# A change to a kernel

A Trainium2 kernel in raw Bass. Each change is traced through the code before it is run; then its result is given, and at the end why.

## The kernel

This version passes the check below. Parts that the changes do not touch are left out, as marked.

~~~python
from contextlib import ExitStack
import math
import numpy as np
import concourse.bass as bass
from concourse import mybir
P = 128
CHUNKS = 5
SUBS = 5
GROUP = P * CHUNKS
STEP = GROUP * SUBS
SLOTS = CHUNKS * SUBS
WIDE = 250
HALF = 7
ROW0 = 132
PARTS = 3
W0 = PARTS * P + 4
W1C = PARTS * P
EPS = 1e-5
SLOPE = 0.01
BANK = 512
STEPS = (50, 54, 57)
GROUPS = STEPS[0]
HEAD = GROUPS * P
TAIL_EDGE = 283264
RSUBS = 5
HOTS = 3
DEEP = 5
LAGS = 11
SIGMA = 5.0
TAIL_SIGMA = 4.0
MOST = 2
CENTRE = 98
VISITS_AT_ONCE = {1: 8, 2: 6}
AT_ONCE = 4
CHECKED_TO = 12
SOONER = (0, 3, 0)
BUILD_BANKS = (0, 1, 5)
LATE_BANKS = (4, 5)
FIRST_DUE = 150
EMPTY = 9
LATE = 2
ALU = mybir.AluOpType
ACT = mybir.ActivationFunctionType
AX = mybir.AxisListType
# ... lines 45 to 49 left out
def visits_of(a, n, n_nodes, n_edges, sigma=SIGMA):
    e = n_edges * (math.sqrt(min(a + n, n_nodes) / n_nodes) - math.sqrt(a / n_nodes))
    return math.ceil((e + sigma * math.sqrt(e)) / P)
def plan_batches(n_nodes, n_edges):
# ... lines 54 to 66 left out
    for n in reversed(ns):
        vs = [visits_of(a, n, n_nodes, n_edges)]
        for count in ((8, 28, 32, 60) if a == 0 else (P // 2, P // 2) if vs[0] * P > 384 else (P,)):
            batches.append((a, n, [visits_of(a + i * n, n, n_nodes, n_edges) for i in range(count)]))
            a += count * n
    for first, last in zip(STEPS, STEPS[1:]):
        for g in range(first, last, 2):
            batches.append((g * P, 2, [visits_of(g * P + i * 2, 2, n_nodes, n_edges) for i in range(P if g + 1 < last else P // 2)]))
    return batches
def plan_units(batches):
    units = []
    for k, (a, n, vs) in enumerate(batches):
        i = 0
        while i < len(vs):
            m = 1
            while i + m < len(vs) and (m + 1) * n <= AT_ONCE and (a + i * n) // P == (a + (i + m + 1) * n - 1) // P:
                m += 1
            units.append((k, i, m))
            i += m
    return units
def plan_hots(batches):
    hots = []
    for k, (a, n, vs) in enumerate(batches):
        b, most, deep = 0, VISITS_AT_ONCE[n], max(vs)
        while b < len(vs):
            v, m = vs[b], 1
            if v >= most:
                for j in range(0, v, most):
                    hots.append((k, b, 1, j, min(most, v - j)))
            else:
                while b + m < len(vs) and vs[b + m] == v and (v in (1, deep)) and (m + 1) * v <= most:
                    m += 1
                hots.append((k, b, m, 0, v))
            b += m
    return hots
def thirds(n, k):
    return (n + 2 - k) // 3
def program(nc, x, src, dst, W1, b1, Ws0, Wn0, c0, Ws1, Wn1, c1, out, n_nodes):
# ... lines 105 to 134 left out
    assert all(len(unit_groups[q]) == 1 and unit_groups[q][0] < CHECKED_TO for q in checked)
    visits_in = [sum(unit_visits[q] for q in units_of[g]) for g in range(STEPS[2])]
    starts_at = [int(a) for a in np.cumsum([0] + visits_in)]
    hots = plan_hots(batches)
    hots_to = [int(a) for a in np.cumsum([m * n for _, _, m, _, n in hots])]
# ... lines 140 to 143 left out
    assert all(batches[f[0]][1] == 2 for f in hots[hots_in[0]:])
    tails = tiles - GROUPS
    tail_visits = [visits_of((GROUPS + i) * P, P, n_nodes, n_edges, TAIL_SIGMA) for i in range(tails)]
    deepest_tail = max(tail_visits)
    subs = []
    for i, v in enumerate(tail_visits):
        m = -(-v // CHUNKS)
        at = [v * j // m for j in range(m + 1)]
        subs += [(i, a, b - a) for a, b in zip(at, at[1:])]
    subs_of = [[u for u, s in enumerate(subs) if s[0] == i] for i in range(tails)]
    n_subs = len(subs)
    tails_of = [tiles - n for n in STEPS]
    first_sub = [subs_of[STEPS[nth] - GROUPS][0] for nth in range(3)]
    steps_before = [sum(STEPS[:nth]) for nth in range(4)]
    tails_before = [sum(tails_of[:nth]) for nth in range(4)]
    subs_before = [sum(n_subs - f for f in first_sub[:nth]) for nth in range(4)]
    gathered_to, so_far = [], [0] * RSUBS
    for nth in range(3):
        for u in range(first_sub[nth], n_subs):
            m = subs_before[nth] + u - first_sub[nth]
            so_far[m % RSUBS] += subs[u][2]
            gathered_to.append(so_far[m % RSUBS])
    built_in = [{}, dict(zip((12, 23, 34, 45), range(STEPS[0], STEPS[1]))), dict(zip((14, 28, 42), range(STEPS[1], STEPS[2])))]
    due_at, tail_at, dense_at, order, rank_at, places = [], [], [], [], [], []
    for nth in range(3):
        steps = STEPS[nth]
        before_sub = [sum(n * max(1.0, 18 / tail_visits[i]) for i, _, n in subs[first_sub[nth]:u]) for u in range(n_subs)]
        due_at.append([int(FIRST_DUE + (steps * tiles - 8 - FIRST_DUE) * before_sub[u] / before_sub[-1]) for u in range(n_subs)])
        ends_at = {due_at[nth][subs_of[i][-1]] // tiles if nth else i + steps - tails_of[0]: i for i in range(steps - GROUPS, tails_of[0])}
        assert len(ends_at) == tails_of[nth] and min(ends_at) >= 2
        tail_at.append([ends_at.get(s) for s in range(steps)])
        if nth == 0:
            dense_at.append(list(range(steps)))
        else:
            kept = iter(dense_at[-1][:-3:-1] + dense_at[-1][:-2])
            dense_at.append([built_in[nth][s] if s in built_in[nth] else next(kept) for s in range(steps)])
        places.append(2 * steps + EMPTY)
        tile_at = [t for s in range(steps) for t in (dense_at[nth][s], None if tail_at[nth][s] is None else GROUPS + tail_at[nth][s])]
        tile_at[-2:-2] = [None] * EMPTY
        order.append([t for t in tile_at if t is not None])
        rank_at.append([None if t is None else order[nth].index(t) for t in tile_at])
    loads_to, stores_to, so_far = {}, {}, [[0, 0], [GROUPS // 2, GROUPS // 2]]
    for nth in range(1, 3):
        for s in range(2, STEPS[nth]):
            k = (s + nth) % 2
            if s in built_in[nth]:
                so_far[1][k] += nth == 1
                stores_to[built_in[nth][s]] = so_far[1][k]
            else:
                so_far[0][k] += 1
                loads_to[nth, s] = so_far[0][k]
    assert all(len(o) == tiles for o in order) and (n_edges - TAIL_EDGE) % P == 0
    table0 = nc.dram_tensor("table0", [rows, ROW0], F32).ap()
    table1 = nc.dram_tensor("table1", [rows, 2 * P], F32).ap()
    table2 = nc.dram_tensor("table2", [rows, 2 * P], F32).ap()
    hidden = nc.dram_tensor("hidden", [rows, P], F32).ap()
    parts0 = nc.dram_tensor("parts0", [rows, W0], BF16).ap()
    parts1 = nc.dram_tensor("parts1", [rows, W1C], BF16).ap()
    parts2 = nc.dram_tensor("parts2", [rows, W1C], BF16).ap()
    counts = nc.dram_tensor("counts", [STEPS[1], P, tiles * P], BF16).ap()
    records = nc.dram_tensor("records", [n_edges + pad, 2], F32).ap()
    ends_d = nc.dram_tensor("ends_d", [rows + 1], F32).ap()
    tail_d = [nc.dram_tensor(f"tail_d{k}", [n_edges - TAIL_EDGE + P * deepest_tail], I32).ap() for k in range(2)]
    tables = (table0, table1, table2)
    parts_of = (parts0, parts1, parts2)
    with ExitStack() as ctx:
        def sb(name, shape, dt=F32):
            return ctx.enter_context(nc.sbuf_tensor(name, shape, dt))
        def sem(name):
            return ctx.enter_context(nc.semaphore(name))
        C_COLS = tiles * P // 2
        XP_COLS = tiles * W0 // 2
        A_X = 2 * C_COLS
        A_RING = A_X + XP_COLS
        A_L = A_RING + RSUBS * CHUNKS * W0 // 2
        L_COLS = 4436
        A_K = A_L + L_COLS
        HOT_LOW = max(VISITS_AT_ONCE.values()) * P // 2
        HOT_COLS = HOT_LOW + max(n * m for n, m in VISITS_AT_ONCE.items()) * tiles // 2
        TAIL_COLS = tails * deepest_tail
        K_COLS = 4 * key_cols + keys // 2 + P // 2 + HOTS * HOT_COLS + P + 1280 + 2 * TAIL_COLS + RSUBS * CHUNKS * P // 2
        arena_cols = A_K + K_COLS
        arena = sb("arena", [P, arena_cols])
        def view(at, *shape, dt=F32, p=P):
            n = int(np.prod(shape))
            a = arena[0:p, at:at + (n if dt in (F32, I32) else (n + 1) // 2)]
            if dt != F32:
                a = a.bitcast(dt)[:, 0:n]
            names = "abcd"[:len(shape)]
            return a.rearrange(f"p ({' '.join(names)}) -> p {' '.join(names)}", **dict(zip(names, shape)))
# ... lines 234 to 263 left out
        S = view(at, RSUBS * CHUNKS, P, dt=BF16)
# ... lines 265 to 273 left out
        A_HOT = at
# ... lines 275 to 279 left out
        A_LAND = at
# ... lines 281 to 287 left out
        X = view(0, tiles, P)
# ... lines 289 to 302 left out
        def part(*shape, dt=F32, p=P):
            a = view(place[0], *shape, dt=dt, p=p)
            n = int(np.prod(shape))
            place[0] += n if dt in (F32, I32) else (n + 1) // 2
            return a
# ... lines 308 to 328 left out
        SPLIT_AT = 9 * HALF
# ... lines 330 to 343 left out
        ps = ctx.enter_context(nc.psum_tensor("ps", [P, 8, BANK], F32))
        def bank(k, a, b, p=P):
            return ps[0:p, k, a:b]
# ... lines 347 to 382 left out
        s_tailin = sem("s_tailin")
        s_tailcast = sem("s_tailcast")
        s_tailps = sem("s_tailps")
        s_tailrel = sem("s_tailrel")
        s_parts0 = sem("s_parts0")
        s_gather = [sem(f"s_gather{s}") for s in range(RSUBS)]
        s_S = sem("s_S")
        s_tail = sem("s_tail")
        s_ownA = sem("s_ownA")
        s_summed = sem("s_summed")
        s_c = [sem(f"s_c{k}") for k in range(2)]
        s_xp = [sem(f"s_xp{k}") for k in range(halves)]
        s_xfree = sem("s_xfree")
        s_agg = sem("s_agg")
        s_free = sem("s_free")
        s_aggt = sem("s_aggt")
        s_freet = sem("s_freet")
        s_tin = [sem(f"s_tin{k}") for k in range(DEEP)]
        s_xin = [sem(f"s_xin{k}") for k in range(DEEP)]
        s_chain = sem("s_chain")
        s_u = sem("s_u")
        s_ups = sem("s_ups")
        s_uT = sem("s_uT")
        s_w1 = sem("s_w1")
        s_w1free = sem("s_w1free")
        s_x1 = sem("s_x1")
        s_x1st = [sem(f"s_x1st{k}") for k in range(3)]
        s_var = sem("s_var")
        s_std = sem("s_std")
        s_shift = sem("s_shift")
        s_h = sem("s_h")
# ... lines 414 to 420 left out
        def load_flag(eng, k):
            eng.wait_ge(s_flag, k + 1)
            return eng.value_load(flags_i[0:1, k:k + 1], min_val=0, max_val=1)
        def tile_rows(t, table, width, count=HALF):
            return table[t * P:(t + count) * P, 0:width].rearrange("(t p) f -> p t f", p=P)
        def fed(nth, r):
            return nth * tiles + r
        def fed_x(nth, r):
            return (nth // 2) * tiles + r
        def at(nth, p):
            return rank_at[nth][p] if 0 <= p < places[nth] else None
        def ticks_of(nth, s):
            return range(2 * s, 2 * s + 2 if s < STEPS[nth] - 1 else places[nth])
        def unit_bank(q):
            return BUILD_BANKS[q % 3] if unit_groups[q][0] < GROUPS else LATE_BANKS[q % 2]
        def w1_bank(j):
            return bank(7, 2 * P, 3 * P) if j < 2 * GROUPS - 2 else bank(5, 0, P)
        def stage_of(nth, s):
            return (s + nth) % 2
        def stored(k, n):
            return 32 * thirds(n, k)
        def products_after(g, w):
            if g == 0 or w < 5:
                return 0
            return min(tiles, tiles * (w - 4) // max(1, visits_in[g] - 7))
        def hot_at(w):
            return next((i for i in range(len(hots)) if hots_to[i] - hots[i][2] * hots[i][4] >= w), len(hots))
        def during(w):
            return min(hot_at(w + 1) - 1 + HOTS, hots_in[0] - 1)
        def in_slot(g, part):
            return starts_at[g] + int(visits_in[g] * part)
        sub_after, ready_before, gather_at = {}, {}, {}
        take_before, settle_before, finish_before = {}, {}, {}
        for g in range(1, GROUPS):
            s = g - 1
            due = [] if tail_at[0][s] is None else subs_of[tail_at[0][s]]
            for e, n in enumerate(due):
                w = starts_at[g] + 14 + (visits_in[g] - 14) * e // len(due)
                sub_after.setdefault(w, []).append(n)
                ready_before.setdefault(hot_at(max(starts_at[g], w - 20)), []).append(n)
                gather_at.setdefault(max(starts_at[1], w - 40), []).append(n)
            for e in range(2):
                take_before.setdefault(during(starts_at[g] + 2 + 5 * e), []).append(2 * s + e)
                settle_before.setdefault(during(in_slot(g, 0.66 if e else 0.22)), []).append(2 * s + e)
                finish_before.setdefault(during(in_slot(g, 0.78 if e else 0.4)), []).append(2 * s + e)
        last_due = subs_of[tail_at[0][-1]]
        hots_before_batch = [next(i for i in range(len(hots)) if hots[i][0] == k) for k in range(n_batches)]
        key_before = {hots_before_batch[k] + min(5, sum(f[0] == k for f in hots) - 1): k + 1 for k in range(1, batches_to[0] - 1)}
        visit_at = [(q, b * batches[k][1] * tiles, j, batches[k][2][i + b]) for q, (k, i, m) in enumerate(units) for b in range(m) for j in range(batches[k][2][i + b])]
        hot_of = [(i, e) for i, (_, m, _, _, n) in enumerate([(f[0], f[2], 0, 0, f[4]) for f in hots]) for e in range(m * n)]
        CAST, TURN_DST, GET_DST, TURN_SRC, GET_SRC = 100, 180, 230, 260, 310
        turned = (10, 10, deepest_tail - 20)
        assert GET_SRC < visits_in[0] - 20 and tails * 10 <= BANK and 0 < turned[2] <= 10
        room_steps = sum(1 + sum(vs[i] != vs[i - 1] for i in range(1, len(vs))) for vs in [b[2] for b in batches] + [tail_visits])
        chunk_rank = [[max(order[nth].index(t) for t in range(c * HALF, (c + 1) * HALF)) for c in range(halves)] for nth in range(2)]
        chunk_order = [sorted(range(halves), key=lambda c: chunk_rank[nth][c]) for nth in range(2)]
        early = (halves - LATE) * HALF
        sequence = [(0, e) for e in range(early)] + [(1, e) for e in range(early // 2)] + [(0, e) for e in range(early, tiles)]
        sequence += [(1, e) for e in range(early // 2, tiles)] + [(s, e) for s in range(2, STEPS[2]) for e in range(tiles)]
        drain_after = ({10: [0], 18: [1], 26: [2], 50: [3, 4, 5], 58: [6], 66: [7]}, {18: [0, 1, 2], 26: [3], 34: [4]})
        last_ticks = [dict(zip((8, 28, 48, 62, 76, 82, 87, 91, 94, 96, 97), ticks_of(nth, STEPS[nth] - 1))) for nth in range(3)]
        ready_after = [[[] for _ in range(STEPS[nth])] for nth in range(3)]
        for nth in range(1, 3):
            for n in range(first_sub[nth] + RSUBS, n_subs):
                ready_after[nth][max(1, due_at[nth][n - RSUBS] // tiles)].append(n)
        turn_at = ({}, {240: batches_to[0], 436: batches_to[0] + 1}, {240: batches_to[1], 436: batches_to[1] + 1})
        turned_by = ({}, {2: batches_to[0], 4: batches_to[0] + 1}, {2: batches_to[1], 4: batches_to[1] + 1})
        assert batches_to == [n_batches - 4, n_batches - 2, n_batches] and len(last_ticks[0]) == EMPTY + 2 and at(1, 3) is None and at(2, 3) is None
        f_acc = view(0, max(rows, windows * WIDE))
        f_x = view(0, tiles, P)
# ... lines 491 to 535 left out
        F_PE, F_DVE, F_ACT, F_IN, F_ST = (5, 3, 1), (4, 2, 1), (5, 3, 0), (32, 16, 32), (32, 16, 16)
        def apart(eng):
            eng.sem_inc(s_apart[eng.engine])
        def gone(per, nth, t):
            return sum(per[:nth]) * tiles + per[nth] * t
        def start_general(eng):
            eng.sem_inc(s_fstart, 1)
            eng.wait_ge(s_fstart, 5)
        def general_sync(sp):
# ... lines 545 to 552 left out
            for nth in range(3):
                sp.wait_ge(s_fagg, nth + 1)
                for t in range(tiles):
                    rows_t = slice(t * P, (t + 1) * P)
                    if nth or t:
                        sp.wait_ge(s_fst, gone(F_ST, nth, t))
                    if nth == 0:
# ... lines 560 to 757 left out
        def _(sp):
# ... lines 759 to 793 left out
            def load_c(nth, s):
                k = stage_of(nth, s)
                sp.wait_ge(s_agg, steps_before[nth] + s - 1)
                if s - 2 in built_in[nth] and nth == 1:
                    sp.wait_ge(s_counts[k], 16 * stores_to[built_in[nth][s - 2]])
                sp.dma_start(stage[k].rearrange("p a n -> p (a n)"), counts[dense_at[nth][s]]).then_inc(s_c[k], 16)
            def load_tile(nth, r):
                n, m = fed(nth, r), fed_x(nth, r)
# ... lines 802 to 831 left out
            def load_next(nth, j):
                r = at(nth, j + 1)
                if j >= 1 and r is not None:
                    load_tile(nth, r)
            def load_first(nth):
                for p in range(2):
                    if at(nth, p) is not None:
                        load_tile(nth, at(nth, p))
            def load_ahead(nth, e):
                c = chunk_order[nth - 1][e]
                for k in range(3):
                    sp.wait_ge(s_pst[k], stored(k, (nth - 1) * tiles + chunk_rank[nth - 1][c] + 1))
                if e < halves - 1:
                    sp.wait_ge(s_xfree, (nth - 1) * (halves - 1) + e + 1)
                else:
                    sp.wait_ge(s_agg, steps_before[nth])
                sp.dma_start(Xp[:, c * HALF:(c + 1) * HALF, 0:W1C],
                             parts_of[nth][c * HALF * P:(c + 1) * HALF * P, :].rearrange("(t p) f -> p t f", p=P)).then_inc(s_xp[c], 16)
            def last_step(nth):
                for j in ticks_of(nth, STEPS[nth] - 1):
                    load_next(nth, j)
                for e in range(halves):
                    load_ahead(nth + 1, e)
            sp.wait_ge(s_recd, 32)
            sp.wait_ge(s_taild, 4 * 16)
            with sp.If(load_flag(sp, 0)):
# ... lines 858 to 872 left out
                for k in range(2):
                    sp.wait_ge(s_counts[k], 16 * (GROUPS // 2))
                for nth in range(1, 3):
                    for k in range(3):
# ... lines 877 to 920 left out
            def lows(k):
                m, deep = len(batches[k][2]), deepest[k]
                if k >= 2:
                    act.wait_ge(s_hot, hots_before_batch[k - 1])
                act.wait_ge(s_recps, k + 1)
                act.activation(low[:, k % 2, 0:deep * m, :].rearrange("p (b j) e -> p b j e", b=m),
                               bank(6, 0, deep * m).rearrange("p (j b) -> p b j", b=m).unsqueeze(3).to_broadcast([P, m, deep, 2]), ACT.Copy).then_inc(s_low, 1)
            def evict(q, k):
                a, b = unit_nodes[q]
                g = unit_groups[q][0]
                act.wait_ge(s_visit, visits_to[q])
                check = dict(accum_out=csum[:, checked.index(q):checked.index(q) + 1]) if q in checked else {}
                with nc.allow_low_precision(reason="whole numbers up to 256 are exact"):
                    act.activation(stage[k][:, :, a - g * P:b - g * P],
                                   ps[:, unit_bank(q), 0:(b - a) * tiles].rearrange("p (n a) -> p a n", n=b - a),
                                   ACT.Copy, **check).then_inc(s_evict, 1)
            def products_out(nth, j):
                r = at(nth, j - 9 + SOONER[nth])
                if r is not None and nth < 2:
                    n = nth * tiles + r
                    act.wait_ge(s_y, n + 1)
                    if n >= 3:
                        act.wait_ge(s_pst[n % 3], 32 * (n // 3))
                    act.activation(split[:, n % 3, 0:P], bank(7, 0, P), ACT.Copy)
                    act.activation(yS[:, n % 3, :], bank(7, 0, 2 * P), ACT.Copy).then_inc(s_yS, 1)
            def store_last(nth, j):
                r = at(nth, j - 4)
                if r is not None and nth == 0:
                    t = order[nth][r]
                    act.wait_ge(s_x1, r + 1)
                    act.dma_start(hidden[t * P:(t + 1) * P, :], x1[:, r % 3, :]).then_inc(s_x1st[r % 3], 16)
                r = at(nth, j - 10 + SOONER[nth])
                if r is not None and nth < 2:
                    n, t = nth * tiles + r, order[nth][r]
                    act.wait_ge(s_split, n + 1)
                    act.dma_start(parts_of[nth + 1][t * P:(t + 1) * P, :], split[:, n % 3, :]).then_inc(s_pst[n % 3], 16)
                    act.dma_start(tables[nth + 1][t * P:(t + 1) * P, P:2 * P], yS[:, n % 3, P:2 * P]).then_inc(s_pst[n % 3], 16)
# ... lines 958 to 971 left out
            def turned_u(nth, j):
                r = at(nth, j - 2)
                if r is not None and nth == 0:
                    act.wait_ge(s_ups, r + 1)
                    if r >= 2:
                        act.wait_ge(s_w1, r - 1)
                    act.activation(uT[:, r % 2, :], bank(4, 0, P), ACT.Copy).then_inc(s_uT, 1)
            def turned_h(nth, j):
                r = at(nth, j - 7 + SOONER[nth])
                if r is not None and nth < 2:
                    n = nth * tiles + r
                    act.wait_ge(s_hps, n + 1)
                    if n >= 2:
                        act.wait_ge(s_y, n - 1)
                    act.activation(hT[:, r % 2, :], bank(6, 0, P), ACT.Copy).then_inc(s_hT, 1)
            def deviation(nth, j):
                r = at(nth, j - 4)
                if r is not None and nth == 0:
                    act.wait_ge(s_var, r + 1)
                    if r >= 2:
                        act.wait_ge(s_shift, r - 1)
                    act.activation(tile_std[:, r % 2:r % 2 + 1], tile_mv[:, r % 2, 1:2], ACT.Sqrt, bias=eps_c[:, :]).then_inc(s_std, 1)
# ... lines 994 to 1040 left out
                def tick(nth, j):
                    if nth == 1 or j > 2 * GROUPS - 2:
                        store_last(nth, j - 1)
                    products_out(nth, j)
                    activate(nth, j)
                    turned_u(nth, j)
                    turned_h(nth, j)
                    deviation(nth, j)
# ... lines 1049 to 1068 left out
        def _(pool):
# ... lines 1070 to 1086 left out
            for t in range(tiles):
# ... lines 1088 to 1092 left out
                if t == 20:
                    done = 0
                    for k, (a, n, vs) in enumerate(batches):
                        pool.memset(room[:, k:k + 1], float(P * vs[0])).then_inc(s_room, 1)
                        done += 1
                        for i in range(1, len(vs)):
                            if vs[i] != vs[i - 1]:
# ... lines 1100 to 1102 left out
                                done += 1
                    pool.memset(tail_room, float(P * tail_visits[0])).then_inc(s_room, 1)
                    done += 1
                    for i in range(1, tails):
# ... lines 1107 to 1113 left out
            def land(k):
                pool.indirect_dma_start(landing[k][0:len(batches[k][2]), :, :].rearrange("p e k -> p (e k)"), None, records,
                                        bass.IndirectOffsetOnAxis(ap=first_edge[0:len(batches[k][2]), k:k + 1], axis=0)).then_inc(s_land[k % 3], 16)
            def gather(nth, n):
                m = subs_before[nth] + n - first_sub[nth]
                i, first, count = subs[n]
                if m >= RSUBS:
                    pool.wait_ge(s_tail, m - RSUBS + 1)
                for c in range(count):
                    pool.indirect_dma_start(ring[:, m % RSUBS * CHUNKS + c, 0:W0 if nth == 0 else W1C], None, parts_of[nth],
                                            bass.IndirectOffsetOnAxis(ap=tail_idx[:, i, first + c:first + c + 1], axis=0)).then_inc(s_gather[m % RSUBS], 16)
            with pool.If(load_flag(pool, 0)):
                pool.wait_ge(s_recd, 32)
# ... lines 1127 to 1159 left out
                for nth in range(1, 3):
# ... lines 1161 to 1163 left out
                    for k in range(3):
                        pool.wait_ge(s_pst[k], stored(k, nth * tiles))
                    for n in range(first_sub[nth], n_subs):
                        gather(nth, n)
            with pool.If(load_flag(pool, 1)):
                general_gpsimd(pool)
        @block.tensor
        def _(pe):
# ... lines 1172 to 1206 left out
            def turn_tail(part):
                chunk = 0
                for b, n in zip((2, 3, 7), turned):
                    for j in range(n):
                        t = pe.transpose(bank(b, j * tails, (j + 1) * tails), tail_f[0:tails, part, chunk * P:(chunk + 1) * P], ident[0:tails, 0:tails])
                        chunk += 1
                t.then_inc(s_tailps, 1)
            def subgroup(nth, n):
                m = subs_before[nth] + n - first_sub[nth]
                i, first, count = subs[n]
                i -= STEPS[nth] - GROUPS
                b, w = (3, W0) if nth == 0 else (2 + i % 2, W1C)
                if first == 0:
                    if nth == 0 and i:
                        pe.wait_ge(s_freet, i)
                    elif nth:
                        pe.wait_ge(s_free, GROUPS)
                        pe.wait_ge(s_freet, tails_before[nth] + i - 1)
                pe.wait_ge(s_S, m + 1)
                pe.wait_ge(s_gather[m % RSUBS], 16 * gathered_to[m])
                for c in range(count):
                    e = m % RSUBS * CHUNKS + c
                    t = pe.matmul(bank(b, 0, w), S[:, e, :], ring[:, e, 0:w], start=first + c == 0, stop=first + c == tail_visits[subs[n][0]] - 1, skip_group_check=True)
                t.then_inc(s_tail, 1)
                if first + count == tail_visits[subs[n][0]]:
                    pe.sem_inc(s_aggt, 1)
            w1_out, y_out = [0], [0]
            def w1_product(nth, j):
                r = at(nth, j - 3)
                if r is not None and nth == 0:
                    pe.wait_ge(s_uT, r + 1)
                    if r:
                        pe.wait_ge(s_w1free, r)
                    pe.wait_ge(s_yS, y_out[0])
                    pe.matmul(w1_bank(j), uT[:, r % 2, :], w_t[:, 0, :], start=True, stop=True).then_inc(s_w1, 1)
                    w1_out[0] = r + 1
            def small_products(nth, j):
                r = at(nth, j - 7 + SOONER[nth])
                if r is not None and nth < 2:
                    n = nth * tiles + r
                    pe.wait_ge(s_h, n + 1)
# ... lines 1248 to 1252 left out
                r = at(nth, j - 8 + SOONER[nth])
                if r is not None and nth < 2:
                    n = nth * tiles + r
                    pe.wait_ge(s_hT, n + 1)
# ... lines 1257 to 1262 left out
            def turn_u(nth, j):
                r = at(nth, j - 2)
                if r is not None and nth == 0:
                    pe.wait_ge(s_u, r + 1)
                    if r:
                        pe.wait_ge(s_uT, r)
                    pe.wait_ge(s_key, records_out[0])
                    pe.transpose(bank(4, 0, P), u[:, r % 2, :], ident[:, :]).then_inc(s_ups, 1)
                    turned_out[0] = r + 1
            def visit(w):
                q, c_0, j, v = visit_at[w]
                width = batches[units[q][0]][1] * tiles
                banks = 3 if unit_groups[q][0] < GROUPS else 2
                if w == visits_to[q] - unit_visits[q] and q >= banks:
                    pe.wait_ge(s_evict, evicts_to[q - banks])
                f, c = hot_of[w]
                if c == 0:
                    pe.wait_ge(s_hot, f + 1)
                pe.matmul(bank(unit_bank(q), c_0, c_0 + width), hot_low[f % HOTS][:, c * P:(c + 1) * P], hot_key[f % HOTS][:, c * width:(c + 1) * width],
                          start=j == 0, stop=j == v - 1, skip_group_check=True).then_inc(s_visit, 1)
            def product(nth, s, e):
# ... lines 1284 to 1314 left out
                if last and e in last_ticks[nth]:
                    turn_u(nth, last_ticks[nth][e])
                    w1_product(nth, last_ticks[nth][e])
                    small_products(nth, last_ticks[nth][e])
                elif not last and (nth == 0 or s >= 2):
                    if e == 20:
                        turn_u(nth, 2 * s)
# ... lines 1322 to 1329 left out
            with pe.If(load_flag(pe, 0)):
                turn_records(0)
                turn_records(1)
                seen = 0
                for g in range(GROUPS):
                    e = 0
                    for q in units_of[g]:
# ... lines 1337 to 1358 left out
                for e in range(tiles):
# ... lines 1360 to 1362 left out
                    product(0, GROUPS - 1, e)
                pe.wait_ge(s_evict, evicts_of[GROUPS - 1])
                for nth in range(1, 3):
                    n = first_sub[nth]
# ... lines 1367 to 1389 left out
        def _(dve):
            held = [0]
            def own(ins):
                held[0] += 1
                ins.then_inc(s_own, 1)
                dve.wait_ge(s_own, held[0])
# ... lines 1396 to 1421 left out
            def count_near(q):
                a, b = q * HALF, (q + 1) * HALF
                dve.wait_ge(s_neargot[q % 7], 16 * HALF * (q // 7 + 1))
                own(dve.tensor_tensor(below, near[q % 7], node_id[:, a:b].unsqueeze(2).to_broadcast([P, HALF, P]), ALU.is_le))
                dve.tensor_reduce(upto[:, a:b], below, AX.X, ALU.add).then_inc(s_counted, 1)
                dve.wait_ge(s_counted, q + 1)
            def statistics(q):
                for j in range(HALF):
                    d = dve.bn_stats(stats[:, j, :], X[:, q * HALF + j, :])
                own(d)
                for j in range(HALF):
                    d = dve.bn_aggr(mv[:, q * HALF + j, :], stats[:, j, :])
                own(d)
# ... lines 1435 to 1461 left out
            def scales(own, s_root_in, s_root):
                own(dve.tensor_scalar(root, deg, 1.0, None, ALU.max))
                own(dve.reciprocal(rdeg[:, :], root))
                dve.sem_inc(s_root_in, 1)
                dve.wait_ge(s_root, 1)
                own(dve.reciprocal(dinv[:, :], root))
# ... lines 1468 to 1475 left out
            scales(own, s_sqrt_in, s_sqrt)
            dve.sem_inc(s_sqrt_in, 1)
            own(dve.tensor_copy(dinv4[:, :, 0], dinv[:, :]))
            own(dve.tensor_tensor(dinv_rest, dinv[:, :], dinv4[:, :, 0], ALU.subtract))
# ... lines 1480 to 1485 left out
            def ownA(ins):
                heldA[0] += 1
                ins.then_inc(s_ownA, 1)
                dve.wait_ge(s_ownA, heldA[0])
            def keys_of(k):
                a, n, vs = batches[k]
                m, deep = len(vs), deepest[k]
                if k:
                    dve.wait_ge(s_key, k)
                if k >= 2:
                    dve.wait_ge(s_hot, hots_before_batch[k - 1])
                ownA(dve.tensor_scalar(block_key[:, 0:m], iota_w[:, 0:m], float(n * tiles), float(a * tiles + CENTRE), ALU.mult, ALU.add))
                dve.wait_ge(s_recps, k + 1)
                dve.tensor_tensor(key[:, k % 2, 0:deep * m, :].rearrange("p (b j) e -> p b j e", b=m),
                                  bank(4, 0, deep * m).rearrange("p (j b) -> p b j", b=m).unsqueeze(3).to_broadcast([P, m, deep, 2]),
                                  block_key[:, 0:m].unsqueeze(2).unsqueeze(3).to_broadcast([P, m, deep, 2]), ALU.subtract).then_inc(s_key, 1)
            def one_hots(f):
                k, b, m, j, n = hots[f]
                deep, width, visits = deepest[k], batches[k][1] * tiles, m * n
                c = b * deep + j
                at_c = slice(c, c + visits) if m == 1 or n == deep else slice(c, c + (m - 1) * deep + 1, deep)
                if hots[f - 1][0] != k or f == 0:
                    dve.wait_ge(s_key, k + 1)
                    dve.wait_ge(s_low, k + 1)
                if f >= HOTS:
                    dve.wait_ge(s_visit, hots_to[f - HOTS])
                dve.tensor_tensor(hot_low[f % HOTS][:, 0:visits * P].rearrange("p (v f e) -> p v f e", v=visits, e=2),
                                  low[:, k % 2, at_c, :].unsqueeze(2).to_broadcast([P, visits, P // 2, 2]),
                                  iota_l.rearrange("p (f e) -> p f e", e=2).unsqueeze(1).to_broadcast([P, visits, P // 2, 2]), ALU.is_equal)
                dve.tensor_tensor(hot_key[f % HOTS][:, 0:visits * width].rearrange("p (v f e) -> p v f e", v=visits, e=2),
                                  key[:, k % 2, at_c, :].unsqueeze(2).to_broadcast([P, visits, width // 2, 2]),
                                  iota_k[:, 0:width].rearrange("p (f e) -> p f e", e=2).unsqueeze(1).to_broadcast([P, visits, width // 2, 2]),
                                  ALU.is_equal).then_inc(s_hot, 1)
            def split_table(n):
                k, a, b = n % 2, n * HALF, (n + 1) * HALF
                dve.wait_ge(s_tout, n + 1)
                full = tout[:, k, :, 0:P]
                one, two, three = (Xp[:, a:b, j * P:(j + 1) * P] for j in range(PARTS))
                dve.tensor_copy(Xp[:, a:b, PARTS * P:W0], dinv4[:, a:b, :])
                ownA(dve.tensor_copy(one, full))
                ownA(dve.tensor_tensor(rest, full, one, ALU.subtract))
                ownA(dve.tensor_copy(two, rest))
                dve.tensor_tensor(three, rest, two, ALU.subtract).then_inc(s_split0, 1)
                dve.wait_ge(s_split0, n + 1)
            def ready(nth, n):
                m = subs_before[nth] + n - first_sub[nth]
                i, first, count = subs[n]
                e = m % RSUBS * CHUNKS
                if m >= RSUBS:
                    dve.wait_ge(s_tail, m - RSUBS + 1)
                dve.tensor_tensor(S[:, e:e + count, :].rearrange("p c (f e) -> p c f e", e=2),
                                  tail_rel[:, i, first:first + count, :].unsqueeze(2).to_broadcast([P, count, P // 2, 2]),
                                  iota_l.rearrange("p (f e) -> p f e", e=2).unsqueeze(1).to_broadcast([P, count, P // 2, 2]), ALU.is_equal).then_inc(s_S, 1)
            def tail_columns(part):
                dve.wait_ge(s_tailps, part + 1)
                if part == 0:
                    dve.wait_ge(s_key, sum(f <= hot_at(GET_DST) for f in key_before) + 2)
                    ownA(dve.tensor_scalar(block_key[:, 0:tails], iota_w[:, 0:tails], float(P), float(HEAD), ALU.mult, ALU.add))
                chunk = 0
# ... lines 1545 to 1555 left out
            def then(ins):
                chain[0] += 1
                ins.then_inc(s_chain, 1)
                dve.wait_ge(s_chain, chain[0])
            def take(nth, j):
                r = at(nth, j - 2)
                if r is None:
                    return
                t, n, e = order[nth][r], nth * tiles + r, r % 2
                i3, x3 = fed(nth, r), fed_x(nth, r)
                if t < STEPS[nth]:
                    s = dense_at[nth].index(t)
                    b = 2 if nth == 0 else s % 2
                    dve.wait_ge(s_agg, steps_before[nth] + s + 1)
                else:
                    i = t - STEPS[nth]
                    b = 3 if nth == 0 else 2 + i % 2
                    dve.wait_ge(s_aggt, tails_before[nth] + i + 1)
                if nth == 0:
                    dve.tensor_reduce(s0[:, t:t + 1], bank(b, PARTS * P, PARTS * P + 3), AX.X, ALU.add)
                if n:
                    dve.wait_ge(s_u, n)
                then(dve.tensor_reduce(agg, bank(b, 0, PARTS * P).rearrange("p (k f) -> p f k", k=PARTS), AX.X, ALU.add))
                dve.sem_inc(s_free if t < STEPS[nth] else s_freet, 1)
                dve.wait_ge(s_tin[i3 % DEEP], 16 * (i3 // DEEP + 1))
                if nth == 0 and r >= 2:
                    dve.wait_ge(s_ups, r - 1)
                if nth == 1 and r >= 2:
                    dve.wait_ge(s_h, n - 1)
                if nth == 2 and r >= 2:
                    dve.wait_ge(s_out[e], 16 * (r // 2))
                if nth == 0:
                    dve.tensor_tensor(s0b[:, t:t + 1], s0[:, t:t + 1], dinv[:, t:t + 1], ALU.mult)
                    dve.tensor_tensor(u[:, e, :], tin[:, i3 % DEEP, 0:P], agg, ALU.mult).then_inc(s_u, 1)
                elif nth == 1:
                    dve.scalar_tensor_tensor(u[:, e, :], agg, rdeg[:, t:t + 1], tin[:, i3 % DEEP, 0:P], ALU.mult, ALU.add).then_inc(s_u, 1)
                else:
                    then(dve.scalar_tensor_tensor(v, agg, rdeg[:, t:t + 1], tin[:, i3 % DEEP, 0:P], ALU.mult, ALU.add))
                    dve.wait_ge(s_xin[x3 % DEEP], 16 * (x3 // DEEP + 1))
                    dve.tensor_tensor(u[:, e, :], v, xin[:, x3 % DEEP, :], ALU.add).then_inc(s_u, 1)
            def settle(j):
                r = at(0, j - 4)
                if r is None:
                    return
                t, e = order[0][r], r % 2
                dve.wait_ge(s_w1, r + 1)
                then(dve.scalar_tensor_tensor(v, bias0[:, :], s0b[:, t:t + 1], w1_bank(j - 1), ALU.mult, ALU.add))
                dve.sem_inc(s_w1free, 1)
                then(dve.scalar_tensor_tensor(v, tin[:, r % DEEP, 0:P], s0[:, t:t + 1], v, ALU.mult, ALU.add))
                then(dve.scalar_tensor_tensor(v, v, SLOPE, v, ALU.mult, ALU.max))
                dve.wait_ge(s_xin[r % DEEP], 16 * (r // DEEP + 1))
                if r >= 3:
                    dve.wait_ge(s_x1st[r % 3], 16 * (r // 3))
                    dve.wait_ge(s_h, r - 2)
                dve.tensor_tensor(x1[:, r % 3, :], v, xin[:, r % DEEP, :], ALU.add).then_inc(s_x1, 1)
                dve.wait_ge(s_x1, r + 1)
                if r >= 2:
                    dve.wait_ge(s_std, r - 1)
                then(dve.bn_stats(stats[:, e, :], x1[:, r % 3, :]))
                dve.bn_aggr(tile_mv[:, e, :], stats[:, e, :]).then_inc(s_var, 1)
            def finish(j):
                r = at(0, j - 5)
                if r is None:
                    return
                e = r % 2
                dve.wait_ge(s_std, r + 1)
                if r >= 2:
                    dve.wait_ge(s_h, r - 1)
                then(dve.reciprocal(tile_rstd[:, e:e + 1], tile_std[:, e:e + 1]))
                dve.scalar_tensor_tensor(tile_shift[:, e:e + 1], tile_mv[:, e, 0:1], -1.0, tile_rstd[:, e:e + 1], ALU.mult, ALU.mult).then_inc(s_shift, 1)
            def split_tile(nth, j):
                r = at(nth, j - 10 + SOONER[nth])
                if r is None:
                    return
                n = nth * tiles + r
                dve.wait_ge(s_yS, n + 1)
                a, b, c = (split[:, n % 3, k * P:(k + 1) * P] for k in range(PARTS))
                dve.tensor_tensor(yS[:, n % 3, P:2 * P], yS[:, n % 3, P:2 * P], bias12[:, nth, :], ALU.add)
                then(dve.tensor_tensor(left, yS[:, n % 3, 0:P], a, ALU.subtract))
                then(dve.tensor_copy(b, left))
                dve.tensor_tensor(c, left, b, ALU.subtract).then_inc(s_split, 1)
                dve.wait_ge(s_split, n + 1)
            def tick(nth, j):
                if nth == 0:
                    settle(j)
                take(nth, j)
                if nth == 0:
                    finish(j)
                if nth < 2:
                    split_tile(nth, j)
            with dve.If(load_flag(dve, 0)):
                keys_of(0)
                keys_of(1)
                for n in range(halves):
                    split_table(n)
                dve.wait_ge(s_iotak, 1)
                for f in range(hots_in[0]):
                    if f in key_before:
                        keys_of(key_before[f])
                    if f == hot_at(CAST):
                        dve.wait_ge(s_tailin, 32)
                        ownA(dve.tensor_copy(tail_f[0:tails, 0, :], tail_in[0:tails, 0, :]))
                        dve.tensor_copy(tail_f[0:tails, 1, :], tail_in[0:tails, 1, :]).then_inc(s_tailcast, 1)
                    if f == hot_at(GET_DST):
                        tail_columns(0)
                    if f == hot_at(GET_SRC):
                        tail_columns(1)
                    for j in take_before.get(f, []):
                        take(0, j)
                    for n in ready_before.get(f, []):
                        ready(0, n)
                    for j in settle_before.get(f, []):
                        settle(j)
                    for j in finish_before.get(f, []):
                        finish(j)
                        split_tile(0, j)
                    if f == hot_at(starts_at[CHECKED_TO + 1]):
                        dve.wait_ge(s_evict, evicts_to[checked[-1]])
                        ownA(dve.tensor_reduce(worst[:, :], csum[:, :], AX.X, ALU.max))
                        dve.sem_inc(s_summed, 1)
                    one_hots(f)
                for n in last_due:
                    ready(0, n)
                for nth in range(3):
                    for s in range(GROUPS - 1 if nth == 0 else 0, STEPS[nth]):
                        for j in ticks_of(nth, s):
                            tick(nth, j)
                        if s in turned_by[nth]:
                            keys_of(turned_by[nth][s])
                        if s + 1 in built_in[nth]:
                            g = built_in[nth][s + 1]
                            for f in range(hot_at(starts_at[g]), hot_at(starts_at[g + 1])):
                                one_hots(f)
                        for n in ready_after[nth][s]:
                            ready(nth, n)
                    for j in range(places[nth], places[nth] + LAGS):
                        tick(nth, j)
                    for n in range(first_sub[nth + 1], first_sub[nth + 1] + RSUBS) if nth < 2 else []:
                        ready(nth + 1, n)
                dve.wait_ge(s_all, 2)
# ... lines 1696 to 1701 left out
_INS = ["x", "src", "dst", "L0_gnn_W1_w", "L0_gnn_W1_b", "L1_gnn_W_self0", "L1_gnn_W_neigh0", "L1_gnn_b0",
        "L1_gnn_W_self1", "L1_gnn_W_neigh1", "L1_gnn_b1"]
def kernel(**inputs):
# ... lines 1705 to 1711 left out
    for name in _INS:
# ... lines 1713 to 1716 left out
        args.append(nc.dram_tensor(f"in_{name}", a.shape, mybir.dt.from_np(a.dtype), kind="ExternalInput").ap())
    args.append(nc.dram_tensor("out", (rows, P), F32, kind="ExternalOutput").ap())
# ... lines 1719 to 1722 left out
~~~

## The check

Each version is built for the chip and then run in the instruction-level simulator with its race detector on. The run must end, and the outputs must be finite and agree with the reference within bounds. A version can fail by a data race, a semaphore race, a deadlock, NaN or inf, wrong values, a read of memory that it has not written, or a refusal by the build. The simulator fills memory that was never written with NaN and refuses most reads of bytes that still belong to an earlier tile.

## Change 1, to the kernel above

~~~diff
--- before.py
+++ after.py
@@ -178,7 +178,8 @@
             kept = iter(dense_at[-1][:-3:-1] + dense_at[-1][:-2])
             dense_at.append([built_in[nth][s] if s in built_in[nth] else next(kept) for s in range(steps)])
         places.append(2 * steps + EMPTY)
-        tile_at = [t for s in range(steps) for t in (dense_at[nth][s], None if tail_at[nth][s] is None else GROUPS + tail_at[nth][s])]
+        pairs = [(dense_at[nth][s], None if tail_at[nth][s] is None else GROUPS + tail_at[nth][s]) for s in range(steps)]
+        tile_at = [t for pair in pairs for t in (pair if nth else pair[::-1])]
         tile_at[-2:-2] = [None] * EMPTY
         order.append([t for t in tile_at if t is not None])
         rank_at.append([None if t is None else order[nth].index(t) for t in tile_at])
@@ -395,7 +396,6 @@
         s_xfree = sem("s_xfree")
         s_agg = sem("s_agg")
         s_free = sem("s_free")
-        s_aggt = sem("s_aggt")
         s_freet = sem("s_freet")
         s_tin = [sem(f"s_tin{k}") for k in range(DEEP)]
         s_xin = [sem(f"s_xin{k}") for k in range(DEEP)]
@@ -455,14 +455,15 @@
             s = g - 1
             due = [] if tail_at[0][s] is None else subs_of[tail_at[0][s]]
             for e, n in enumerate(due):
-                w = starts_at[g] + 14 + (visits_in[g] - 14) * e // len(due)
+                w = starts_at[g] + 1 + 2 * e if e < 2 else in_slot(g, 0.3 + 0.45 * (e - 2) / (len(due) - 3))
                 sub_after.setdefault(w, []).append(n)
-                ready_before.setdefault(hot_at(max(starts_at[g], w - 20)), []).append(n)
+                ready_before.setdefault(hot_at(max(starts_at[1], w - 20)), []).append(n)
                 gather_at.setdefault(max(starts_at[1], w - 40), []).append(n)
             for e in range(2):
-                take_before.setdefault(during(starts_at[g] + 2 + 5 * e), []).append(2 * s + e)
+                take_before.setdefault(during(starts_at[g] + 1 if e else in_slot(s, 0.85)), []).append(2 * s + e)
                 settle_before.setdefault(during(in_slot(g, 0.66 if e else 0.22)), []).append(2 * s + e)
                 finish_before.setdefault(during(in_slot(g, 0.78 if e else 0.4)), []).append(2 * s + e)
+        take_before.setdefault(during(in_slot(GROUPS - 1, 0.85)), []).append(2 * GROUPS - 2)
         last_due = subs_of[tail_at[0][-1]]
         hots_before_batch = [next(i for i in range(len(hots)) if hots[i][0] == k) for k in range(n_batches)]
         key_before = {hots_before_batch[k] + min(5, sum(f[0] == k for f in hots) - 1): k + 1 for k in range(1, batches_to[0] - 1)}
@@ -1228,8 +1229,6 @@
                     e = m % RSUBS * CHUNKS + c
                     t = pe.matmul(bank(b, 0, w), S[:, e, :], ring[:, e, 0:w], start=first + c == 0, stop=first + c == tail_visits[subs[n][0]] - 1, skip_group_check=True)
                 t.then_inc(s_tail, 1)
-                if first + count == tail_visits[subs[n][0]]:
-                    pe.sem_inc(s_aggt, 1)
             w1_out, y_out = [0], [0]
             def w1_product(nth, j):
                 r = at(nth, j - 3)
@@ -1570,7 +1569,7 @@
                 else:
                     i = t - STEPS[nth]
                     b = 3 if nth == 0 else 2 + i % 2
-                    dve.wait_ge(s_aggt, tails_before[nth] + i + 1)
+                    dve.wait_ge(s_tail, subs_before[nth] + subs_of[t - GROUPS][-1] - first_sub[nth] + 1)
                 if nth == 0:
                     dve.tensor_reduce(s0[:, t:t + 1], bank(b, PARTS * P, PARTS * P + 3), AX.X, ALU.add)
                 if n:
@@ -1638,7 +1637,8 @@
             def tick(nth, j):
                 if nth == 0:
                     settle(j)
-                take(nth, j)
+                if nth or j >= 2 * GROUPS:
+                    take(nth, j)
                 if nth == 0:
                     finish(j)
                 if nth < 2:
@@ -1676,6 +1676,7 @@
                     one_hots(f)
                 for n in last_due:
                     ready(0, n)
+                take(0, 2 * GROUPS - 1)
                 for nth in range(3):
                     for s in range(GROUPS - 1 if nth == 0 else 0, STEPS[nth]):
                         for j in ticks_of(nth, s):
~~~

### Trace

1. The hunks, in order.
- `tile_at`: for `nth == 0` each pair becomes (tail, dense). This alters `order[0]`, `rank_at[0]` and `at(0, p)`.
- `s_aggt` is no longer declared.
- The places `w` of the tail subgroups move. This touches `sub_after`, `ready_before` (floor now `starts_at[1]`), `gather_at`, bank 3, `S`, `ring`, `s_S`, `s_gather`, `s_tail` and `s_freet`.
- `take_before` moves: even ticks go to 0.85 of slot `s`, odd ticks to `starts_at[g] + 1`. Tick 98 is added.
- `pe.sem_inc(s_aggt, 1)` is removed from `subgroup`.
- `take` waits on `s_tail` for a tail tile.
- `tick` skips `take` for `nth == 0` and `j < 100`.
- `take(0, 99)` is added after the `last_due` readies.

2. Positions. `take(0, j)` handles position `j - 2`. Position 2s is now the tail tile of step s and position 2s+1 is dense tile s. `places[0]` is 109. Positions 98 to 106 are empty, 107 is the last tail and 108 is dense 49. `ends_at` for `nth == 0` is `i + 50 - tails`, at least 2, so positions 0 and 2 are empty. The assert tests only `at(1, 3)` and `at(2, 3)`, which keep the old order.

3. Is any take lost or doubled? `take_before` holds j = 0..97 from the loop and 98 from the added line, and 99 is called directly. `ticks_of(0, 49)` is `range(98, 109)`, followed by 109..119, and `take` runs there for j ≥ 100. Each j is taken once; positions 107 and 108 fall at j = 109 and 110.

4. The wait on `s_tail`. `t.then_inc(s_tail, 1)` sits on the last matmul of each subgroup. The wait value is m + 1 for the tile's last subgroup, with m formed as in `subgroup`; `subs[n][0]` equals `t - GROUPS`. The Trainium skill, "PSUM — Partial Sum Buffer", states that matmuls complete in program order and that an increment attached to the matmul fires on completion. The bank read is therefore ordered after all the tile's matmuls. The next tile's writes still wait on `s_freet`.

5. The divisor `len(due) - 3`. The assert `0 < turned[2] <= 10` puts `deepest_tail` in 21..30. `at(1, 3) is None` and `TAIL_EDGE` suggest the sizes. With `tiles = 98` (`CENTRE`, last tick 97), `tails` is 48. If `TAIL_EDGE` lies a little below `n_edges * sqrt(50/98)`, `n_edges` is about 400000; this size is inferred, as the lines are left out.
- First tail: 400000·(sqrt(51/98) − sqrt(50/98)) ≈ 2843, plus 4·53 gives 3056, so 24 visits and 5 subgroups.
- Last full tail: about 2050 + 181 = 2231, so 18 visits and 4 subgroups.
- `due` covers i = 0..46 only, since `last_due` takes tile 47, the possibly partial one.
The divisor is 2 or 1, never 0. With 5 subgroups the fractions are 0.3, 0.525 and 0.75; with 4 they are 0.3 and 0.75.

6. When each take runs on VectorE. In g = s+1, `take(0, 2s)` handles position 2s−2, the tail of step s−1. Its subgroups are issued in slot s, the last at 0.75 of it. The take is placed at `during(in_slot(s, 0.85))`. `take(0, 2s+1)` handles dense s−1, at `during(starts_at[s+1] + 1)`, close to the old place of that tile (`starts_at[g] + 2`).

7. Can the tail take block TensorE? `during(w)` is the hot that holds visit w plus `HOTS`. A take placed before `one_hots(f)` stops VectorE with hots up to f−1 built, so TensorE can run through the hot of w and two more. The last subgroup is issued at 0.75, which is before 0.85. Its `ready` sits at `hot_at(w - 20)`, earlier in the VectorE stream. The wait on `s_tail` can be met.

8. The first subgroup of the next tile is at `starts_at[g] + 1` and waits `s_freet >= i`. That increment comes from the take at `during(in_slot(g-1, 0.85))`, about three hots past 0.85. A hot has at most 8 or 6 visits. TensorE reaches the next slot only through hots that VectorE builds, and the take itself needs only step 7's subgroup. No cycle forms on `s_freet` alone.

9. The `ready` calls wait `s_tail >= m - 4`. For the new tile's e = 0 and e = 1, `ready` is at `hot_at(starts_at[g] - 19)` and `hot_at(starts_at[g] - 17)`, inside slot g−1. For e = 0, m−5 is the previous tile's first subgroup or older. For e = 1 it is the previous tile's second or older. Both were issued at the start of slot g−1. For e = 4, m−5 is the previous tile's last subgroup. Every such wait looks back a slot. `gather` has the same wait, at w−40, and closes by the same count. The order of `ready` calls must rise with m. Subgroups e = 0 and e = 1 may share a hot, and they are appended in order. The head holds about 285000 edges over 50 groups, and the last slot has about 2870 edges or more before padding. With pairs of nodes at one visit each there are at least 64 visits, so 0.75·v − 20 of one slot stays below v − 19.

10. The chain after `take`. Take the even position p = 2s−2.
- `s_u` comes at about 0.85 of slot s, plus up to three hots.
- `turn_u(0, 2s)` runs at `e == 20` of product s, in slot s+1 by the way `take_before` is keyed.
- `settle(2s+2)` comes a slot later.
This take came earlier than before, so `s_u` is ready sooner. The odd position p = 2s−1 is taken at the start of slot s+1, near its old place at +7, but it now waits on `s_agg >= s`. `products_after` reaches `tiles` at w = `visits_in[g] - 3` of slot s, before the boundary, and the take is three hots beyond it. The lines that issue the products are left out.

11. Does the earlier even take wait on something late? `s_ups >= r - 1` needs `turn_u` of rank r−2, position p−2, done at e = 20 of slot s, well before 0.85. `s_tin` needs `load_tile` of position 2s−2, issued by `load_next` at j = 2s−3; the placing and waits of that call are left out. It refills slot `r % 5`, last read by `settle` of rank r−5, which is position 2s−7 when all places are full. That settle is j = 2s−3, at 0.66 of slot s−1, a full slot ahead of the take. `u[:, e]` is guarded by `s_ups`, and `agg` by `s_u >= n`, which needs takes in rising rank. The keys run: 2s at 0.85 of slot s, 2s+1 in slot s+1, 2s+2 at its 0.85. With at least 64 visits per slot, 0.85·v lies some 10 visits before the next slot's +1, so the keys do not fall, and equal keys keep append order. Tick 98 has a key at or above tick 97's, capped at `hots_in[0] - 1`.

12. The end of the first layer. `take(0, 98)` reads the tail of step 48 and frees bank 3 before the `last_due` subgroups. `take(0, 99)` reads dense 48, whose products end in slot 49, and frees bank 2 for product 49. It precedes `settle(98)`. It writes `agg`, `s0[:, t]`, `s0b[:, t]` and `u`, the last guarded by `s_ups` for position 95, turned in slot 49. `v` is untouched for `nth == 0`. At j = 109 and 110 the tail is taken and then dense 49. Dense 49's `s_agg >= 50` follows product e = 97, where `last_ticks` has reached tick 108. The later ticks drain in lines left out, and both tiles are turned at j = 109 and 110, after that point.

13. Weighing. No fault follows from the printed lines. The riskiest new access is the earlier read of bank 3 in `take`. It is closed by `dve.wait_ge(s_tail, ...)` on the matmul's own increment, and the refill is closed by `pe.wait_ge(s_freet, i)`. The remaining risk is a deadlock through the unseen placing of loads and products. The forecast is a pass.

Verdict before the run: it passes the check (chance of passing: 66 in 100).

### Result

The version passed the check. It also gave the right result on a Trainium2 chip.

## Why change 1 passed

A near version failed with a data race:

~~~text
PsumBankConflict: PSUM bank conflict (core 0): DVE READ(ps) and the earlier PE WRITE(ps) both use PSUM bank 3, partitions 0-31, and nothing orders them: the earlier instruction is PE instruction #10987 and engine DVE is only synchronized with PE instructions through #10970.
Prior Instruction I-37450 :  PE Matmult out=[dt.float32@ps_set+1536:[[4096, 128], [1, 388]]] in=[dt.bfloat16@arena_set+64664:[[102304, 128], [1, 388]], dt.bfloat16@arena_set+86804:[[102304, 128], [1, 128]]] start_tensor_calc=False stop_tensor_calc=True tile_size=(128, 128) tile_position=(0, 0)  update:S[s_tail]++1
[cut]
~~~

From that version to this one:

~~~diff
--- before.py
+++ after.py
@@ -397,5 +397,4 @@
         s_agg = sem("s_agg")
         s_free = sem("s_free")
-        s_aggt = sem("s_aggt")
         s_freet = sem("s_freet")
         s_tin = [sem(f"s_tin{k}") for k in range(DEEP)]
@@ -1231,6 +1230,4 @@
                     t = pe.matmul(bank(b, 0, w), S[:, e, :], ring[:, e, 0:w], start=first + c == 0, stop=first + c == tail_visits[subs[n][0]] - 1, skip_group_check=True)
                 t.then_inc(s_tail, 1)
-                if first + count == tail_visits[subs[n][0]]:
-                    pe.sem_inc(s_aggt, 1)
             w1_out, y_out = [0], [0]
             def w1_product(nth, j):
@@ -1573,5 +1570,5 @@
                     i = t - STEPS[nth]
                     b = 3 if nth == 0 else 2 + i % 2
-                    dve.wait_ge(s_aggt, tails_before[nth] + i + 1)
+                    dve.wait_ge(s_tail, subs_before[nth] + subs_of[t - GROUPS][-1] - first_sub[nth] + 1)
                 if nth == 0:
                     dve.tensor_reduce(s0[:, t:t + 1], bank(b, PARTS * P, PARTS * P + 3), AX.X, ALU.add)
~~~

The riskiest place is the read of bank 3 in `take` for a tail tile, which the change moves earlier. The rule comes from the Trainium skill, "PSUM — Partial Sum Buffer". A semaphore op on the sequencer waits only for dispatch. An increment attached to a matmul fires on completion, and matmuls complete in program order.

The near version kept `pe.sem_inc(s_aggt, 1)` and waited on it. Its message names a stopping matmul 388 wide (`W0`) at offset 1536 (bank 3) with `update:S[s_tail]++1`. That is a tile's last matmul in `subgroup`, PE instruction #10987, while DVE was ordered only through #10970. The reader is likely the `tensor_reduce` in `take`; the tile is not named.

This version waits on `dve.wait_ge(s_tail, subs_before[nth] + subs_of[t - GROUPS][-1] - first_sub[nth] + 1)`, the count that this matmul itself raises. `pe.wait_ge(s_freet, i)` guards the refill.

The starting kernel also has the `s_aggt` lines. There the dense tile came first in each pair, so its wait on `s_agg`, with the `s_visit` waits in `one_hots`, likely covered the tail's matmuls already. The increment of `s_agg` is left out. Putting the tail first and taking it earlier likely removes that cover. By the skill page, the near version could collide or read an unfinished sum on a chip (not run).

The trace in hindsight. Step 4 decided it: the `s_tail` value is m + 1 of the tile's last subgroup, raised by the matmul itself. The trace never asked why `s_aggt` had to go: it was not a completion signal, and the new order exposes that.

Step 5 inferred `tiles = 98` and about 400000 edges, and steps 9 and 11 used those sizes. Steps 10 to 12 rested on left-out lines of `product`, `load_tile` and the drain. The pass settles the open doubts about a zero divisor and, for this run, a deadlock through the placing of loads and products.

To carry over. When a raw Bass change moves a PSUM read closer to its matmuls or ahead of another wait, check that its own wait, or an earlier wait of the same engine, proves the last matmul complete, as a wait that counts an increment attached to that matmul or to a later one does. A bare `sem_inc` after that matmul may have been covered only by some other wait ahead of the read.
